# Softmax reciprocals turned on VectorE before being parked in DRAM, so the output scaling becomes contiguous

A Trainium2 kernel in raw Bass, reviewed for correctness before it was run.

## The reference

~~~python
import numpy as np
import jax
import jax.numpy as jnp
def _softmax(x, axis=-1):
    return jax.nn.softmax(x, axis=axis)
def _gelu(x):
    return jax.nn.gelu(x, approximate=True)
def _silu(x):
    return jax.nn.silu(x)
def _sigmoid(x):
    return jax.nn.sigmoid(x)
def _layernorm(x, axis=-1, eps=1e-05):
    m = jnp.mean(x, axis=axis, keepdims=True)
    v = jnp.var(x, axis=axis, keepdims=True)
    return (x - m) / jnp.sqrt(v + eps)
def _scatter_add(tgt, idx, src, axis=0):
    return tgt.at[idx].add(src)
def _segment_sum(src, seg, n):
    return jax.ops.segment_sum(src, seg, n)
kernel_name = 'mk_xattn_ffn_d1_seqx_r8_db92a5'
def setup_inputs(seed: int=0):
    np.random.seed(seed)
    _w = jnp.asarray
    def _rec_inputs():
        import jax
        import jax.numpy as jnp
        _rk = jax.random.key(seed)
        x = -0.0005207 + 1.001 * jax.random.normal(jax.random.fold_in(_rk, 1), (8, 128, 512), jnp.float32)
        _lenS = 128 - jax.random.randint(jax.random.fold_in(_rk, 7), (8,), 0, max(1, 128 // 4) + 1, jnp.int32)
        _lenS2 = 128 - jax.random.randint(jax.random.fold_in(_rk, 8), (8,), 0, max(1, 128 // 4) + 1, jnp.int32)
        _ctx_4096P = jax.random.normal(jax.random.fold_in(_rk, 11), (8, 16, 512), jnp.float32)
        _ctx_4096c = jax.random.dirichlet(jax.random.fold_in(_rk, 511), 0.3 * jnp.ones((16,), jnp.float32), (8, 128))
        _ctx_4096t = jnp.einsum('bsk,bkd->bsd', _ctx_4096c, _ctx_4096P)
        _ctx_4096t = _ctx_4096t * jax.lax.rsqrt(jnp.mean(jnp.square(_ctx_4096t)) + 1e-12) * 0.953939
        ctx_4096 = -0.00010331 + 0.999899 * (_ctx_4096t + 0.3 * jax.random.normal(jax.random.fold_in(_rk, 611), (8, 128, 512), jnp.float32))
        return (x, ctx_4096)
    x, ctx_4096 = _rec_inputs()
    def _L0_xattn_setup():
        import jax, jax.numpy as jnp
        import numpy as np
        import math
        HIDDEN = 512
        N_HEADS = 32
        HEAD_DIM = 128
        N_KV_HEADS = 4
        N_GROUPS = N_HEADS // N_KV_HEADS
        key = jax.random.key(seed)
        ks = jax.random.split(key, 6)
        B, NL, S = (8, 64, 512)
        latents = jax.random.normal(ks[0], (B, NL, HIDDEN), dtype=jnp.float32)
        context = jax.random.normal(ks[1], (B, S, HIDDEN), dtype=jnp.float32)
        scale = 1.0 / math.sqrt(HIDDEN)
        Wq = jax.random.normal(ks[2], (HIDDEN, N_HEADS * HEAD_DIM), dtype=jnp.float32) * scale
        Wk = jax.random.normal(ks[3], (HIDDEN, N_KV_HEADS * HEAD_DIM), dtype=jnp.float32) * scale
        Wv = jax.random.normal(ks[4], (HIDDEN, N_KV_HEADS * HEAD_DIM), dtype=jnp.float32) * scale
        Wo = jax.random.normal(ks[5], (N_HEADS * HEAD_DIM, HIDDEN), dtype=jnp.float32) * scale
        return {'latents': latents, 'context': context, 'Wq': Wq, 'Wk': Wk, 'Wv': Wv, 'Wo': Wo}
    _L0_xattn_all = _L0_xattn_setup()
    _L0_xattn_in = {k: v for k, v in _L0_xattn_all.items() if k in ('Wq', 'Wk', 'Wv', 'Wo')}
    del _L0_xattn_all
    def _L0_ffn_setup():
        import jax, jax.numpy as jnp
        import numpy as np
        @jax.custom_vjp
        def ste_sign(w):
            return jnp.sign(w)
        def _ste_fwd(w):
            return (jnp.sign(w), w)
        def _ste_bwd(w, g):
            mask = ((w > -1) & (w < 1)).astype(g.dtype)
            return (g * mask,)
        ste_sign.defvjp(_ste_fwd, _ste_bwd)
        key = jax.random.key(seed)
        k = jax.random.split(key, 6)
        B, S, H, O, E = (4, 256, 512, 512, 8)
        return {'x': jax.random.normal(k[0], (B, S, H), dtype=jnp.float32), 'weight': jax.random.normal(k[1], (O, H), dtype=jnp.float32) * 0.02, 'bias': jax.random.normal(k[2], (O,), dtype=jnp.float32) * 0.02, 'gate_w': jax.random.normal(k[3], (E, H), dtype=jnp.float32) * 0.02, 'in_channel_scale': jax.random.normal(k[4], (E, H), dtype=jnp.float32), 'out_channel_scale': jax.random.normal(k[5], (E, O), dtype=jnp.float32)}
    _L0_ffn_all = _L0_ffn_setup()
    _L0_ffn_in = {k: v for k, v in _L0_ffn_all.items() if k in ('weight', 'bias', 'gate_w', 'in_channel_scale', 'out_channel_scale')}
    del _L0_ffn_all
    return {'x': x, 'ctx_4096': ctx_4096, 'L0_xattn_Wq': _L0_xattn_in['Wq'], 'L0_xattn_Wk': _L0_xattn_in['Wk'], 'L0_xattn_Wv': _L0_xattn_in['Wv'], 'L0_xattn_Wo': _L0_xattn_in['Wo'], 'L0_ffn_weight': _L0_ffn_in['weight'], 'L0_ffn_bias': _L0_ffn_in['bias'], 'L0_ffn_gate_w': _L0_ffn_in['gate_w'], 'L0_ffn_in_channel_scale': _L0_ffn_in['in_channel_scale'], 'L0_ffn_out_channel_scale': _L0_ffn_in['out_channel_scale']}
def reference(x, ctx_4096, L0_xattn_Wq, L0_xattn_Wk, L0_xattn_Wv, L0_xattn_Wo, L0_ffn_weight, L0_ffn_bias, L0_ffn_gate_w, L0_ffn_in_channel_scale, L0_ffn_out_channel_scale):
    import jax
    import jax.numpy as jnp
    def _L0_xattn_ref(latents, context, Wq, Wk, Wv, Wo):
        import jax, jax.numpy as jnp
        import numpy as np
        import math
        HIDDEN = 512
        N_HEADS = 32
        HEAD_DIM = 128
        N_KV_HEADS = 4
        N_GROUPS = N_HEADS // N_KV_HEADS
        b, q_len, _ = latents.shape
        kv_len = q_len + context.shape[1]
        hidden_states = jnp.concatenate([context, latents], axis=1)
        q = (latents @ Wq).reshape(b, q_len, N_KV_HEADS, N_GROUPS, HEAD_DIM)
        k = (hidden_states @ Wk).reshape(b, kv_len, N_KV_HEADS, HEAD_DIM)
        v = (hidden_states @ Wv).reshape(b, kv_len, N_KV_HEADS, HEAD_DIM)
        scale = 1.0 / math.sqrt(HEAD_DIM)
        scores = jnp.einsum('bqhgd,bkhd->bhgqk', q, k) * scale
        attn = jax.nn.softmax(scores.astype(jnp.float32), axis=-1).astype(q.dtype)
        out = jnp.einsum('bhgqk,bkhd->bqhgd', attn, v)
        out = out.reshape(b, q_len, N_HEADS * HEAD_DIM)
        return out @ Wo
    def _L0_ffn_ref(x, weight, bias, gate_w, in_channel_scale, out_channel_scale):
        import jax, jax.numpy as jnp
        import numpy as np
        @jax.custom_vjp
        def ste_sign(w):
            return jnp.sign(w)
        def _ste_fwd(w):
            return (jnp.sign(w), w)
        def _ste_bwd(w, g):
            mask = ((w > -1) & (w < 1)).astype(g.dtype)
            return (g * mask,)
        ste_sign.defvjp(_ste_fwd, _ste_bwd)
        B, S, H = x.shape
        xf = x.reshape(-1, H)
        router_logits = xf @ gate_w.T
        routing = jax.nn.softmax(router_logits.astype(jnp.float32), axis=1).astype(x.dtype)
        in_scale = routing @ in_channel_scale
        out_scale = routing @ out_channel_scale
        wb = ste_sign(weight)
        out = xf * in_scale @ wb.T * out_scale + bias
        return out.reshape(B, S, -1)
    x = x + _L0_xattn_ref(_layernorm(x, axis=-1), ctx_4096, L0_xattn_Wq, L0_xattn_Wk, L0_xattn_Wv, L0_xattn_Wo)
    x = x + _L0_ffn_ref(_layernorm(x, axis=-1), L0_ffn_weight, L0_ffn_bias, L0_ffn_gate_w, L0_ffn_in_channel_scale, L0_ffn_out_channel_scale)
    return x
_drawn_inputs = setup_inputs
def setup_inputs(seed=0):
    import zlib
    import numpy as np
    out = dict(_drawn_inputs(seed))
    spreads = {}
    factors = {'L0_ffn_bias': 8.0}
    for name, (base, spread) in spreads.items():
        noise = np.random.default_rng([zlib.crc32(name.encode()), seed]).standard_normal(out[name].shape)
        drawn = base * np.exp(spread * noise) if base else spread * noise
        out[name] = jnp.asarray(drawn.astype(out[name].dtype))
    for name, factor in factors.items():
        out[name] = (out[name] * factor).astype(out[name].dtype)
    return out
~~~

## The kernel before

This version passed the check below.

Parts that the change does not touch are left out, as marked.

~~~python
import concourse.bass as bass
from concourse import mybir
from contextlib import ExitStack
HI, LO = 0, 1
TERMS = ((HI, HI), (HI, LO), (LO, HI))
def xattn_ffn(nc, x, ctx, wq, wk, wv, wo, ffn_w, ffn_b, gate_w, in_cs, out_cs, out):
    fp32 = mybir.dt.float32
    f32r = mybir.dt.float32r
    ALU = mybir.AluOpType
    ACT = mybir.ActivationFunctionType
    AX = mybir.AxisListType
    P = 128
    B, T, D = x.shape
    HC = D // P
    HEADS = wq.shape[1] // P
    G = wk.shape[1] // P
    QH = 4
    QUADS = HEADS // G // QH
    KEYS = 2 * T
    KC = KEYS // P
    E = gate_w.shape[0]
    HALF = 4
    NHALF = B // HALF
    UNITS = NHALF * QH
    PRE_UNITS = 2 * B + 2 * G * NHALF
    SCALE = float(P) ** -0.5
    EPS = 1e-5
    OS = 4
    LEAD = 3
    NB = KEYS // 32
    QB = P // 32
    es = ExitStack()
    with es:
        def sb(stack, name, shape, dt=fp32):
            return stack.enter_context(nc.sbuf_tensor(name, shape, dt))
        def sem(name):
            return es.enter_context(nc.semaphore(name))
        k_park = nc.dram_tensor("k_park", (G, P, B, 2, KEYS), fp32).ap()
        v_park = nc.dram_tensor("v_park", (G, P, B, 2, KC, P), fp32).ap()
        p_park = nc.dram_tensor("p_park", (4, QB, P, KC * QH * 32), fp32).ap()
        r_park = nc.dram_tensor("r_park", (4, P * QH), fp32).ap()
        xT = sb(es, "xT", [P, 2, HC, B * T], f32r)
        acc = sb(es, "acc", [P, B, D])
        wq_pair = sb(es, "wq_pair", [P, 2, HC, QH * P], f32r)
        raw_a = sb(es, "raw_a", [P, HC, D])
        raw_b = sb(es, "raw_b", [P, QH, D])
        ident = sb(es, "ident", [P, P])
        y = sb(es, "y", [P, 2, D])
        stats = sb(es, "stats", [P, 2, 6])
        mv = sb(es, "mv", [P, 2 * B, 2])
        vare = sb(es, "vare", [P, 2 * B])
        rstd0 = sb(es, "rstd0", [P, 2 * B])
        nwt = sb(es, "nwt", [P, 2 * B])
        nwt3 = sb(es, "nwt3", [P, 2 * B])
        rstd = sb(es, "rstd", [P, 2 * B])
        neg_half = sb(es, "neg_half", [P, 1])
        gate_raw = sb(es, "gate_raw", [P, D])
        scales = sb(es, "scales", [P, 2, D], f32r)
        nmax = sb(es, "nmax", [P, 2, 2])
        esum = sb(es, "esum", [P, 2, QH])
        rsum = sb(es, "rsum", [P, 2, QH])
        bias_b = sb(es, "bias_b", [P, D])
        gateT = sb(es, "gateT", [P, HC, E])
        with ExitStack() as pre:
            cT = sb(pre, "cT", [P, 2, HC, B * T], f32r)
            wv_pair = sb(pre, "wv_pair", [P, 2, HC, D], f32r)
            craw = sb(pre, "craw", [P, B, D])
            wk_pair = sb(pre, "wk_pair", [P, 2, HC, D], f32r)
            v_stage = sb(pre, "v_stage", [P, 2, G, 2, KC, P], f32r)
            k_stage = sb(pre, "k_stage", [P, 2, HALF, 2, QB, KC, 32], f32r)
        with ExitStack() as att:
            kg = sb(att, "kg", [P, B, 2, KEYS], f32r)
            qT = sb(att, "qT", [P, 2, QH, B * T], f32r)
            wo_pair = sb(att, "wo_pair", [P, 2, QH, D], f32r)
            vg = sb(att, "vg", [P, B, 2, KC, P], f32r)
            prob = sb(att, "prob", [P, 2, 2, KEYS])
            p_turned = sb(att, "p_turned", [P, 2, NB, QH, 32])
            p_high = sb(att, "p_high", [P, QB, KC, QH * 32], f32r)
            r_all = sb(att, "r_all", [P, 2, P, QH])
            p_low = sb(att, "p_low", [P, 2, QB, KC, QH * 32], f32r)
            oT = sb(att, "oT", [P, 2, QH, T], f32r)
            gmin = sb(att, "gmin", [P, 1])
            gbias = sb(att, "gbias", [P, 1])
            gfac = sb(att, "gfac", [P, B])
            gexp = sb(att, "gexp", [P, E])
            gsum = sb(att, "gsum", [P, 1])
            grec = sb(att, "grec", [P, 1])
            route3 = sb(att, "route3", [P, P])
            routeT = sb(att, "routeT", [P, T], f32r)
        with ExitStack() as fin:
            yT = sb(fin, "yT", [P, 2, HC, T])
            oscale = sb(fin, "oscale", [P, OS, D])
        sgnT = wq_pair[:, HI]
        z_pair = wq_pair[:, LO].rearrange("p (n s) (c t) -> p n s c t", n=2, c=HC)
        bank = [es.enter_context(nc.psum_tensor(f"bank{i}", [P, 512], fp32)) for i in range(8)]
        s_bank, t_bank, proj_bank = bank[0:2], bank[2:4], bank[6:8]
        av_bank, wo_bank = bank[4], bank[5]
        router_bank = t_bank * (B // 2)
        oscale_bank = [proj_bank[0]] * B
        prod_bank = [proj_bank[1]] * (B - 2) + [s_bank[0]]
        last_prod = [s_bank[1], av_bank]
        x_in = [sem(f"x_in{b}") for b in range(B)]
        c_in = [sem(f"c_in{b}") for b in range(B)]
        wv_in = [sem(f"wv_in{c}") for c in range(HC)]
        wk_in, wq_in, wo_in, gate_in, bias_in, scales_in = (
            sem(n) for n in ("wk_in", "wq_in", "wo_in", "gate_in", "bias_in", "scales_in"))
        ffn_in = [sem(f"ffn_in{c}") for c in range(HC)]
        k_in = [sem(f"k_in{b}") for b in range(B)]
        v_in = [sem(f"v_in{b}") for b in range(B)]
        v_parked = [sem(f"v_parked{i}") for i in range(2)]
        k_parked = [sem(f"k_parked{i}") for i in range(2)]
        out_stored = sem("out_stored")
        zeroed, const_ready = sem("zeroed"), sem("const_ready")
        scales_hi, scales_ready, route3_zeroed = (
            sem("scales_hi"), sem("scales_ready"), sem("route3_zeroed"))
        wv_hi, wv_lo, wk_hi, wk_lo, wq_hi, wq_lo, wo_hi, wo_lo = (
            sem(n) for n in ("wv_hi", "wv_lo", "wk_hi", "wk_lo", "wq_hi", "wq_lo", "wo_hi", "wo_lo"))
        stats_ready, mv_ready, rstd_ready, rstd_step, y_ready = (
            sem(n) for n in ("stats_ready", "mv_ready", "rstd_ready", "rstd_step", "y_ready"))
        xt_ready, xt_hi, xt_lo, ct_ready, ct_hi, ct_lo = (
            sem(n) for n in ("xt_ready", "xt_hi", "xt_lo", "ct_ready", "ct_hi", "ct_lo"))
        proj_ready, proj_hi, proj_lo = sem("proj_ready"), sem("proj_hi"), sem("proj_lo")
        s_ready, max_ready, exp_ready, turned, p_parked, p_in, r_parked, r_in = (
            [sem(f"{n}{p}") for p in range(2)]
            for n in ("s_ready", "max_ready", "exp_ready", "turned", "p_parked", "p_in", "r_parked",
                      "r_in"))
        rsum_ready, o_scaled = sem("rsum_ready"), sem("o_scaled")
        p_hi, p_lo, av_ready, o_hi, o_lo, wo_ready, wo_free, acc_ready = (
            sem(n) for n in ("p_hi", "p_lo", "av_ready", "o_hi", "o_lo", "wo_ready", "wo_free",
                             "acc_ready"))
        sgn_step, sgn_ready, sgnt_ready, sgnt_copied, gatet_ready, gatet_copied = (
            sem(n) for n in ("sgn_step", "sgn_ready", "sgnt_ready", "sgnt_copied", "gatet_ready",
                             "gatet_copied"))
        yt_ready, yt_copied, logit_ready, gmin_ready, gbias_ready, gexp_ready, route_ready = (
            sem(n) for n in ("yt_ready", "yt_copied", "logit_ready", "gmin_ready", "gbias_ready",
                             "gexp_ready", "route_ready"))
        gsum_ready, grec_ready, gfac_ready = (sem(n) for n in ("gsum_ready", "grec_ready", "gfac_ready"))
        routet_ready, routet_copied, iscale_ready, oscale_ready, oscale_copied = (
            sem(n) for n in ("routet_ready", "routet_copied", "iscale_ready", "oscale_ready",
                             "oscale_copied"))
        route_hi = sem("route_hi")
        z_ready, z_hi, z_lo, ffn_ready, scaled_ready, bias_added, out_ready = (
            sem(n) for n in ("z_ready", "z_hi", "z_lo", "ffn_ready", "scaled_ready", "bias_added",
                             "out_ready"))
        half_ready, half_scaled, half_out = sem("half_ready"), sem("half_scaled"), sem("half_out")
        block = es.enter_context(nc.Block())
        def count(g, per_quad, qd, k):
            return g * (QUADS * per_quad) + (per_quad * qd + k)
        def quad_after(g, qd, k):
            return (g, qd + k) if qd + k < QUADS else (g + 1, qd + k - QUADS)
        def step_after(g, qd, t, k):
            return (g, qd, t + k) if t + k < B else (*quad_after(g, qd, 1), t + k - B)
        def pairs(g, qd, t):
            return g * (QUADS * B // 2) + (B // 2 * qd + t // 2 + 1)
        def head_cols(h):
# ... lines 156 to 162 left out
        def _(sp):
# ... lines 164 to 193 left out
            sp.dma_start(gate_raw[0:E, :], gate_w).then_inc(gate_in, 16)
            sp.dma_start(bias_b[:, :], ffn_b.rearrange("(a n) -> a n", a=1).broadcast_to((P, D))
                         ).then_inc(bias_in, 16)
            for b in range(B):
# ... lines 198 to 203 left out
                    for c in range(HC):
                        load_wq(0, 0, c)
            sp.wait_ge(wk_lo, HC)
            for h in range(QH):
                load_wo(0, 0, h)
            sp.wait_ge(xt_ready, B)
            for part, src in enumerate((in_cs, out_cs)):
                for r in range(3):
                    sp.dma_start(y[32 * r:32 * r + E, part, :], src).then_inc(scales_in, 16)
            for u in range(G * NHALF):
                g, half = divmod(u, NHALF)
                sp.wait_ge(proj_lo, 2 * B + 2 * u + 2)
                sp.dma_start(k_park[g, :, half * HALF:(half + 1) * HALF].rearrange(
                    "p b s k -> p (b s k)"), words(k_stage[:, u % 2]).rearrange("p b s j c k -> p (b s j c k)")
                    ).then_inc(k_parked[u % 2], 16)
            sp.wait_ge(wq_lo, HC)
            for c in range(HC):
                load_wq(0, 1, c)
            for i in range(2):
                sp.wait_ge(v_parked[i], 16 * (B // 2))
                sp.wait_ge(k_parked[i], 16 * (G * NHALF // 2))
            sp.wait_ge(proj_ready, PRE_UNITS)
            def park_p(g, qd, t):
                for p in range(2):
                    sp.wait_ge(turned[p], steps(g, qd, t + 1))
                sp.dma_start(p_park[t % 4].rearrange("i (r j) e -> (i r) (j e)", j=QB),
                             p_turned[:, t % 2].rearrange("p k h q -> p (k h q)")
                             ).then_inc(p_parked[t % 2], 16)
                sp.wait_ge(rsum_ready, steps(g, qd, t + 1))
                sp.dma_start(r_park[t % 4].rearrange("(q h) -> q h", h=QH), rsum[:, t % 2]
                             ).then_inc(r_parked[t % 2], 16)
            def fetch_p(g, qd, t, first=False):
                sp.wait_ge(p_parked[t % 2], 16 * pairs(g, qd, t))
                if not first:
                    sp.wait_ge(av_ready, steps(g, qd, t - 1))
                sp.dma_start(words(p_low[:, t % 2]).rearrange("p i c q -> p i (c q)"),
                             p_park[t % 4].rearrange("i p e -> p i e")).then_inc(p_in[t % 2], 16)
            def fetch_r(g, qd, t, first=False):
                sp.wait_ge(r_parked[t % 2], 16 * pairs(g, qd, t))
                if not first:
                    sp.wait_ge(o_scaled, steps(g, qd, t - 2))
                sp.dma_start(r_all[:, t % 2].rearrange("p q h -> p (q h)"),
                             r_park[t % 4].rearrange("(a n) -> a n", a=1).broadcast_to((P, P * QH))
                             ).then_inc(r_in[t % 2], 16)
            for b in range(LEAD):
                load_k(0, b)
            for b in range(LEAD):
                load_v(0, b)
            park_p(0, 0, 0)
            fetch_p(0, 0, 0, first=True)
            fetch_r(0, 0, 0, first=True)
            park_p(0, 0, 1)
            load_k(0, LEAD)
            load_v(0, LEAD)
            fetch_p(0, 0, 1, first=True)
            def step(g, qd, t, last):
                final = last and qd == QUADS - 1
                first = g == 0 and qd == 0 and t == 0
                if not first and not (final and t + 1 >= B):
                    fetch_p(*step_after(g, qd, t, 1))
                if not (final and t + LEAD - 1 >= B):
                    park_p(*step_after(g, qd, t, LEAD - 1))
                if not (final and t + 1 >= B):
                    fetch_r(*step_after(g, qd, t, 1), first)
                if not final:
                    for h in {1: (0, 1), 5: (2,), 6: (3,)}.get(t, ()):
                        sp.wait_ge(wo_lo, count(g, QH, qd, QH))
                        load_wo(*quad_after(g, qd, 1), h)
                    ng, nqd = quad_after(g, qd, 1)
                    for c in {2: (0, 1), 3: (2,), 4: (3,)}.get(t, ()):
                        sp.wait_ge(wq_lo, count(ng, QH, nqd, QH))
# ... lines 275 to 279 left out
                    for p in range(2):
                        sp.wait_ge(s_ready[p], steps(g, qd, t + 1))
                    sp.wait_ge(av_ready, steps(g, qd, t + 1))
                    load_k(g + 1, t)
                    load_v(g + 1, t)
                if g == 0 and qd == 0 and LEAD + 1 + t < B:
                    load_k(0, LEAD + 1 + t)
                    load_v(0, LEAD + 1 + t)
            def group(g, last):
                for qd in range(QUADS):
                    for t in range(B):
                        step(g, qd, t, last)
            for g in range(G):
                group(g, g == G - 1)
            for b in range(B - 1):
                sp.wait_ge(out_ready, b + 1)
                sp.dma_start(out[b], acc[:, b, :]).then_inc(out_stored, 16)
            for i in range(2):
                cols = slice(i * (D // 2), (i + 1) * (D // 2))
                sp.wait_ge(half_out, i + 1)
                sp.dma_start(out[B - 1][:, cols], acc[:, B - 1, cols]).then_inc(out_stored, 16)
            sp.wait_ge(out_stored, 16 * (B + 1))
        @block.gpsimd
        def _(pool):
            open_loop(pool, p_lo)
            pool.memset(ident[:, :], 0.0).then_inc(zeroed, 1)
            pool.memset(neg_half[:, :], -0.5).then_inc(const_ready, 1)
            pool.memset(scales[:, :, :].bitcast(fp32), 0.0).then_inc(zeroed, 1)
            pool.wait_ge(zeroed, 1)
            pool.affine_select(out=ident[:, :], in_=ident[:, :], compare_op=ALU.not_equal, fill=1.0,
                               base=0, pattern=[[-1, P]], channel_multiplier=1
                               ).then_inc(const_ready, 1)
            def split_lo(pair, raw, c, hi_sem, hi_count, lo_sem):
                pool.wait_ge(hi_sem, hi_count)
                nc.gpsimd.tensor_tensor(pair[:, LO, c, :], raw[:, c, :], pair[:, HI, c, :],
                                        ALU.subtract).then_inc(lo_sem, 1)
            def make_rstd(i):
                sign = 1.0 if i < B else -1.0
                col = slice(i, i + 1)
                pool.wait_ge(mv_ready, i + 1)
                nc.gpsimd.tensor_scalar(vare[:, col], mv[:, i, 1:2], EPS, None, ALU.add
                                        ).then_inc(rstd_step, 1)
                pool.wait_ge(rstd_step, 3 * i + 1)
                nc.gpsimd.tensor_tensor(rstd0[:, col], vare[:, col], neg_half[:, :], ALU.pow
                                        ).then_inc(rstd_step, 1)
                pool.wait_ge(rstd_step, 3 * i + 2)
                nc.gpsimd.tensor_scalar(nwt[:, col], rstd0[:, col], rstd0[:, col], vare[:, col],
                                        ALU.mult, ALU.mult).then_inc(rstd_step, 1)
                pool.wait_ge(rstd_step, 3 * i + 3)
                nc.gpsimd.tensor_scalar(nwt3[:, col], nwt[:, col], -0.5 * sign, 1.5 * sign, ALU.mult,
                                        ALU.add).then_inc(rstd_ready, 1)
                pool.wait_ge(rstd_ready, 2 * i + 1)
                nc.gpsimd.tensor_tensor(rstd[:, col], rstd0[:, col], nwt3[:, col], ALU.mult
                                        ).then_inc(rstd_ready, 1)
            pool.wait_ge(const_ready, 2)
            for b in range(B):
                make_rstd(b)
# ... lines 337 to 340 left out
            def bias_add(b):
                pool.wait_ge(y_ready, B + b + 1)
                nc.gpsimd.tensor_tensor(acc[:, b], acc[:, b], bias_b[:, :], ALU.add
                                        ).then_inc(bias_added, 1)
            def ffn_add(b):
                pool.wait_ge(scaled_ready, b + 1)
                pool.wait_ge(bias_added, b + 1)
                nc.gpsimd.tensor_tensor(acc[:, b], acc[:, b], oscale[:, b % OS], ALU.add
                                        ).then_inc(out_ready, 1)
            def p_rest(g, qd, t):
                pool.wait_ge(p_hi, steps(g, qd, t + 1))
                part = p_low[:, t % 2].rearrange("p i c q -> p (i c q)")
                nc.gpsimd.tensor_tensor(part, part.bitcast(fp32),
                                        p_high[:, :].rearrange("p i c q -> p (i c q)"),
                                        ALU.subtract).then_inc(p_lo, 1)
            def wq_rest(g, qd, h):
                cols = head_cols(h)
                pool.wait_ge(wq_hi, count(g, QH, qd, h + 1))
                nc.gpsimd.tensor_tensor(wq_pair[:, LO, :, cols], raw_a[:, :, cols],
                                        wq_pair[:, HI, :, cols], ALU.subtract).then_inc(wq_lo, 1)
            def wo_rest(g, qd, h):
                pool.wait_ge(wo_hi, count(g, QH, qd, h + 1))
                nc.gpsimd.tensor_tensor(wo_pair[:, LO, h, :], raw_b[:, h, :], wo_pair[:, HI, h, :],
                                        ALU.subtract).then_inc(wo_lo, 1)
            def sgn(c):
                pool.wait_ge(ffn_in[c], 16)
                if c == 0:
                    pool.wait_ge(scales_ready, 1)
                else:
                    pool.wait_ge(sgn_ready, c)
                nc.gpsimd.tensor_scalar(y[:, 0], raw_a[:, c], 0.0, None, ALU.is_lt
                                        ).then_inc(sgn_step, 1)
                pool.wait_ge(sgn_step, 2 * c + 1)
                nc.gpsimd.tensor_scalar(raw_a[:, c], raw_a[:, c], 0.0, None, ALU.is_gt
                                        ).then_inc(sgn_step, 1)
                pool.wait_ge(sgn_step, 2 * c + 2)
                nc.gpsimd.tensor_tensor(raw_a[:, c], raw_a[:, c], y[:, 0], ALU.subtract
                                        ).then_inc(sgn_ready, 1)
# ... lines 379 to 409 left out
            for g in range(G - 1):
                group(g, False)
            pool.memset(route3[:, :], 0.0).then_inc(route3_zeroed, 1)
            pool.wait_ge(bias_in, 16)
            group(G - 1, True)
            make_rstd(2 * B - 1)
            pool.wait_ge(route_ready, B - 1)
            ffn_add(B - 4)
            bias_add(B - 2)
            ffn_add(B - 3)
            pool.wait_ge(route_ready, B)
            bias_add(B - 1)
            ffn_add(B - 2)
        @block.scalar
        def _(act):
# ... lines 425 to 464 left out
            for u in range(G * NHALF):
                if 3 <= u < 6:
                    if u == 3:
                        act.wait_ge(scales_in, 96)
                        act.wait_ge(zeroed, 2)
                    rows = slice(32 * (u - 3), 32 * (u - 3) + E)
                    copy(scales[rows], y[rows]).then_inc(scales_hi, 1)
                if u >= 2:
                    act.wait_ge(k_parked[u % 2], 16 * (u // 2))
                for kc in range(KC):
                    n = 2 * B + 2 * u + kc
                    act.wait_ge(proj_ready, n + 1)
                    copy(k_stage[:, u % 2, :, HI, :, kc, :],
                         proj_bank[n % 2][:, :].rearrange("p (b r j) -> p b j r", b=HALF, j=QB)
                         ).then_inc(proj_hi, 1)
            for i in range(2):
# ... lines 481 to 489 left out
            def exps(g, qd, t, p, first=False):
                act.wait_ge(max_ready[p], steps(g, qd, t + 1))
                act.wait_ge(turned[p], steps(g, qd, t))
                if not first:
                    act.wait_ge(rsum_ready, steps(g, qd, t - 1))
                for j in range(2):
                    h = 2 * p + j
                    ins = nc.scalar.activation(prob[:, p, j], s_bank[p][:, j * KEYS:(j + 1) * KEYS],
                                               ACT.Exp, bias=nmax[:, p, j:j + 1],
                                               accum_out=esum[:, t % 2, h:h + 1])
                ins.then_inc(exp_ready[p], 1)
            def p_half(g, qd, t, first=False):
                act.wait_ge(p_in[t % 2], 16 * pairs(g, qd, t))
                if not first:
                    act.wait_ge(av_ready, steps(g, qd, t))
# ... lines 505 to 521 left out
            def o_half(g, qd, t):
                act.wait_ge(o_scaled, steps(g, qd, t))
                act.wait_ge(wo_ready, steps(g, qd, t))
                copy(oT[:, HI].rearrange("p h (i q) -> p h i q", i=QB),
                     av_bank[:, :].rearrange("p (i h q) -> p h i q", i=QB, h=QH)).then_inc(o_hi, 1)
            def sgn_copy(c):
                act.wait_ge(sgnt_ready, c + 1)
# ... lines 529 to 644 left out
            oscale_copy(B - 1)
        @block.vector
        def _(dve):
            open_loop(dve, *max_ready, rsum_ready, *turned, o_lo, acc_ready)
            def subtract(dst, a, b):
                return nc.vector.tensor_tensor(dst, a, b, ALU.subtract)
            def layer_stats(i, b):
                nc.vector.bn_stats(stats[:, i % 2], acc[:, b, :]).then_inc(stats_ready, 1)
                dve.wait_ge(stats_ready, i + 1)
                nc.vector.bn_aggr(mv[:, i], stats[:, i % 2]).then_inc(mv_ready, 1)
            def layer_norm(i, b):
                dve.wait_ge(rstd_ready, 2 * i + 2)
                nc.vector.tensor_scalar(y[:, i % 2], acc[:, b, :], mv[:, i, 0:1], rstd[:, i:i + 1],
                                        ALU.subtract, ALU.mult).then_inc(y_ready, 1)
            def xt_rest(b):
                dve.wait_ge(xt_hi, b + 1)
# ... lines 661 to 693 left out
                    dve.wait_ge(proj_hi, n + 1)
                    subtract(v_stage[:, b % 2, :, LO, kc, :],
                             proj_bank[n % 2][:, :].rearrange("p (g d) -> p g d", g=G),
                             v_stage[:, b % 2, :, HI, kc, :]).then_inc(proj_lo, 1)
            for u in range(G * NHALF):
                if u == 6:
                    dve.wait_ge(scales_hi, 3)
                    subtract(scales[32:32 + E], y[32:32 + E], scales[32:32 + E]).then_inc(scales_ready, 1)
                for kc in range(KC):
                    n = 2 * B + 2 * u + kc
                    dve.wait_ge(proj_hi, n + 1)
                    subtract(k_stage[:, u % 2, :, LO, :, kc, :],
                             proj_bank[n % 2][:, :].rearrange("p (b r j) -> p b j r", b=HALF, j=QB),
                             k_stage[:, u % 2, :, HI, :, kc, :]).then_inc(proj_lo, 1)
            def q_rest(g, qd, u):
                half, h = divmod(u, QH)
                dve.wait_ge(proj_hi, count(g, UNITS, qd, PRE_UNITS + u + 1))
                cols = slice(half * 512, (half + 1) * 512)
                nc.vector.scalar_tensor_tensor(qT[:, LO, h, cols], proj_bank[u % 2][:, :], SCALE,
                                               qT[:, HI, h, cols], ALU.mult, ALU.subtract
                                               ).then_inc(proj_lo, 1)
            def row_max(g, qd, t, p):
                dve.wait_ge(s_ready[p], steps(g, qd, t + 1))
                nc.vector.tensor_reduce(nmax[:, p], s_bank[p][:, :].rearrange(
                    "p (h k) -> p h k", h=2), AX.X, ALU.max, negate=True).then_inc(max_ready[p], 1)
            def row_recip(g, qd, t, first=False):
                for p in range(2):
                    dve.wait_ge(exp_ready[p], steps(g, qd, t + 1))
                if not first:
                    dve.wait_ge(r_parked[t % 2], 16 * pairs(g, qd, t) - 16)
                nc.vector.reciprocal(rsum[:, t % 2], esum[:, t % 2]).then_inc(rsum_ready, 1)
            def turn(g, qd, t, p, first=False):
                dve.wait_ge(exp_ready[p], steps(g, qd, t + 1))
                if not first:
                    dve.wait_ge(p_parked[t % 2], 16 * pairs(g, qd, t) - 16)
                nc.vector.transpose(
                    p_turned[:, t % 2, :, 2 * p:2 * p + 2, :].rearrange("p k h q -> p h k q"),
                    prob[:, p].rearrange("p h (k e) -> p h k e", e=32)).then_inc(turned[p], 1)
            def accumulate(g, qd, t):
                dve.wait_ge(wo_ready, steps(g, qd, t + 1))
                nc.vector.tensor_tensor(acc[:, t], wo_bank[:, :], acc[:, t], ALU.add
                                        ).then_inc(acc_ready, 1)
            def o_scale(g, qd, t):
                dve.wait_ge(av_ready, steps(g, qd, t + 1))
                dve.wait_ge(r_in[t % 2], 16 * pairs(g, qd, t))
                o = av_bank[:, :].rearrange("p (i h q) -> p i h q", i=QB, h=QH)
                nc.vector.tensor_tensor(o, o, r_all[:, t % 2].rearrange("p (i q) h -> p i h q", i=QB),
                                        ALU.mult).then_inc(o_scaled, 1)
            def o_rest(g, qd, t):
                dve.wait_ge(o_hi, steps(g, qd, t + 1))
                subtract(oT[:, LO].rearrange("p h (i q) -> p h i q", i=QB),
                         av_bank[:, :].rearrange("p (i h q) -> p h i q", i=QB, h=QH),
                         oT[:, HI].rearrange("p h (i q) -> p h i q", i=QB)).then_inc(o_lo, 1)
            def ffn_stats(b):
                dve.wait_ge(acc_ready, steps(G - 1, QUADS - 1, b + 1))
                layer_stats(B + b, b)
            def z_make(b):
                dve.wait_ge(iscale_ready, b + 1)
                nc.vector.tensor_tensor(router_bank[b][:, :], router_bank[b][:, :],
                                        yT[:, b % 2].rearrange("p c t -> p (c t)"), ALU.mult
                                        ).then_inc(z_ready, 1)
            def z_rest(b):
                dve.wait_ge(z_hi, b + 1)
                subtract(z_pair[:, b % 2, LO],
                         router_bank[b][:, :].rearrange("p (c t) -> p c t", c=HC),
                         z_pair[:, b % 2, HI]).then_inc(z_lo, 1)
            def gate_max(b):
                dve.wait_ge(logit_ready, b + 1)
                nc.vector.tensor_reduce(gmin[:, :], router_bank[b][:, 0:E], AX.X, ALU.min
                                        ).then_inc(gmin_ready, 1)
                dve.wait_ge(gmin_ready, b + 1)
                dve.wait_ge(rstd_ready, 2 * (B + b) + 2)
                if b >= 1:
                    dve.wait_ge(gexp_ready, b)
                nc.vector.tensor_scalar(gbias[:, :], gmin[:, :], rstd[:, B + b:B + b + 1], -1.0, ALU.mult,
                                        ALU.mult).then_inc(gbias_ready, 1)
            def gate_route(b):
                dve.wait_ge(gexp_ready, b + 1)
                if b >= 1:
                    dve.wait_ge(routet_ready, b)
                blocks = route3[:, :].bitcast(f32r).rearrange("p (r e) -> p r e", r=4)
                nc.vector.tensor_scalar(blocks[:, 0:2, 0:E],
                                        gexp[:, :].unsqueeze(1).to_broadcast([P, 2, E]),
                                        1.0, None, ALU.mult).then_inc(route_hi, 1)
                dve.wait_ge(route_hi, b + 1)
                subtract(blocks[:, 2, 0:E], gexp[:, :], blocks[:, 0, 0:E]).then_inc(route_ready, 1)
            def gate_factor(b):
                nc.vector.tensor_reduce(gsum[:, :], gexp[:, :], AX.X, ALU.add).then_inc(gsum_ready, 1)
                dve.wait_ge(gsum_ready, b + 1)
                nc.vector.reciprocal(grec[:, :], gsum[:, :]).then_inc(grec_ready, 1)
                dve.wait_ge(grec_ready, b + 1)
                nc.vector.tensor_scalar(gfac[:, b:b + 1], grec[:, :], grec[:, :],
                                        rstd[:, B + b:B + b + 1], ALU.mult, ALU.mult
                                        ).then_inc(gfac_ready, 1)
            def ffn_scale(b):
                dve.wait_ge(ffn_ready, b + 1)
                dve.wait_ge(oscale_copied, b + 1)
                nc.vector.tensor_tensor(oscale[:, b % OS], prod_bank[b][:, :], oscale[:, b % OS], ALU.mult
                                        ).then_inc(scaled_ready, 1)
            def last_out(b, i):
# ... lines 794 to 796 left out
                product = last_prod[i][:, 0:D // 2]
                nc.vector.tensor_tensor(product, product, oscale[:, b % OS, cols], ALU.mult
                                        ).then_inc(half_scaled, 1)
                dve.wait_ge(half_scaled, i + 1)
                dve.wait_ge(bias_added, B)
                nc.vector.tensor_tensor(acc[:, b, cols], product, acc[:, b, cols], ALU.add
                                        ).then_inc(half_out, 1)
            def step(g, qd, t, last):
# ... lines 805 to 823 left out
                if t >= 2:
                    gate_max(t - 2)
                if t >= 3:
                    z_rest(t - 3)
                o_rest(g, qd, t)
                if t + LEAD < B:
                    row_max(g, qd, t + LEAD, 0)
                if t >= 2:
                    gate_route(t - 2)
                if t + LEAD < B:
                    row_max(g, qd, t + LEAD, 1)
                    turn(g, qd, t + LEAD, 0)
                if t >= 2:
                    gate_factor(t - 2)
                if t >= 3:
                    ffn_scale(t - 3)
                if t + LEAD < B:
                    turn(g, qd, t + LEAD, 1)
                    row_recip(g, qd, t + LEAD)
            def group(g, last):
                for qd in range(QUADS):
                    if last and qd == QUADS - 1:
                        dve.wait_ge(route3_zeroed, 1)
                    for t in range(B):
                        if last and qd == QUADS - 1 and t > 0:
                            final_step(t)
                        else:
                            step(g, qd, t, last)
            for u in range(QH):
                q_rest(0, 0, u)
            for t in range(LEAD):
                row_max(0, 0, t, 0)
                row_max(0, 0, t, 1)
                turn(0, 0, t, 0, first=t < 2)
                turn(0, 0, t, 1, first=t < 2)
                row_recip(0, 0, t, first=t < 2)
                q_rest(0, 0, QH + t)
            q_rest(0, 0, QH + LEAD)
            for g in range(G - 1):
                group(g, False)
            group(G - 1, True)
            accumulate(G - 1, QUADS - 1, B - 1)
            z_make(B - 3)
            ffn_stats(B - 1)
            gate_max(B - 2)
            z_rest(B - 3)
            gate_route(B - 2)
            gate_factor(B - 2)
            ffn_scale(B - 3)
            z_make(B - 2)
            gate_max(B - 1)
            z_rest(B - 2)
            gate_route(B - 1)
            gate_factor(B - 1)
            z_make(B - 1)
            z_rest(B - 1)
            ffn_scale(B - 2)
# ... lines 881 to 883 left out
        def _(pe):
# ... lines 885 to 970 left out
            def attend(g, qd, t):
# ... lines 972 to 976 left out
                for vs, ps in ((HI, p_high), (LO, p_high), (HI, p_low[:, t % 2])):
                    if n == 2 * KC:
                        pe.wait_ge(p_lo, steps(g, qd, t + 1))
                    for kc in range(KC):
                        last = nc.tensor.matmul(av_bank[:, :], vg[:, t, vs, kc, :], ps[:, :, kc, :],
                                                start=(n == 0), stop=(n == 3 * KC - 1))
                        n += 1
# ... lines 984 to 1135 left out
_INS = ["x", "ctx_4096", "L0_xattn_Wq", "L0_xattn_Wk", "L0_xattn_Wv", "L0_xattn_Wo", "L0_ffn_weight",
        "L0_ffn_bias", "L0_ffn_gate_w", "L0_ffn_in_channel_scale", "L0_ffn_out_channel_scale"]
def kernel(**inputs):
# ... lines 1139 to 1143 left out
    for name in _INS:
        a = np.ascontiguousarray(inputs[name])
        arrays[f"in_{name}"] = a
        args.append(nc.dram_tensor(f"in_{name}", a.shape, mybir.dt.from_np(a.dtype),
                                   kind="ExternalInput").ap())
    args.append(nc.dram_tensor("out_y", arrays["in_x"].shape, mybir.dt.float32,
                               kind="ExternalOutput").ap())
    xattn_ffn(nc, *args)
    result = run_bass_kernel_spmd(nc, [arrays], core_ids=[0])
    return result.results[0]["out_y"]
~~~

## The change

The reciprocals of the softmax row sums reach every partition through DRAM in the same (block, head, query) order that the attention output bank uses. Each step now writes the reciprocals into the first columns of a zeroed 32-wide tile and turns its 32x32 blocks on VectorE. Four small DMAs park the four useful rows of each block. The broadcast fetch and the multiply over `av_bank` then run over plain contiguous rows, with a new semaphore `r_ready` telling the sync engine that a turned tile is ready.

~~~diff
--- before.py
+++ after.py
@@ -37,9 +37,9 @@
             return es.enter_context(nc.semaphore(name))
         k_park = nc.dram_tensor("k_park", (G, P, B, 2, KEYS), fp32).ap()
         v_park = nc.dram_tensor("v_park", (G, P, B, 2, KC, P), fp32).ap()
         p_park = nc.dram_tensor("p_park", (4, QB, P, KC * QH * 32), fp32).ap()
-        r_park = nc.dram_tensor("r_park", (4, P * QH), fp32).ap()
+        r_park = nc.dram_tensor("r_park", (4, QB, QH, 32), fp32).ap()
         xT = sb(es, "xT", [P, 2, HC, B * T], f32r)
         acc = sb(es, "acc", [P, B, D])
         wq_pair = sb(es, "wq_pair", [P, 2, HC, QH * P], f32r)
         raw_a = sb(es, "raw_a", [P, HC, D])
@@ -57,9 +57,10 @@
         gate_raw = sb(es, "gate_raw", [P, D])
         scales = sb(es, "scales", [P, 2, D], f32r)
         nmax = sb(es, "nmax", [P, 2, 2])
         esum = sb(es, "esum", [P, 2, QH])
-        rsum = sb(es, "rsum", [P, 2, QH])
+        rsum = sb(es, "rsum", [P, 2, 32])
+        r_turned = sb(es, "r_turned", [P, 2, 32])
         bias_b = sb(es, "bias_b", [P, D])
         gateT = sb(es, "gateT", [P, HC, E])
         with ExitStack() as pre:
             cT = sb(pre, "cT", [P, 2, HC, B * T], f32r)
@@ -75,9 +76,9 @@
             vg = sb(att, "vg", [P, B, 2, KC, P], f32r)
             prob = sb(att, "prob", [P, 2, 2, KEYS])
             p_turned = sb(att, "p_turned", [P, 2, NB, QH, 32])
             p_high = sb(att, "p_high", [P, QB, KC, QH * 32], f32r)
-            r_all = sb(att, "r_all", [P, 2, P, QH])
+            r_all = sb(att, "r_all", [P, 2, P * QH])
             p_low = sb(att, "p_low", [P, 2, QB, KC, QH * 32], f32r)
             oT = sb(att, "oT", [P, 2, QH, T], f32r)
             gmin = sb(att, "gmin", [P, 1])
             gbias = sb(att, "gbias", [P, 1])
@@ -123,9 +124,9 @@
         s_ready, max_ready, exp_ready, turned, p_parked, p_in, r_parked, r_in = (
             [sem(f"{n}{p}") for p in range(2)]
             for n in ("s_ready", "max_ready", "exp_ready", "turned", "p_parked", "p_in", "r_parked",
                       "r_in"))
-        rsum_ready, o_scaled = sem("rsum_ready"), sem("o_scaled")
+        rsum_ready, r_ready, o_scaled = sem("rsum_ready"), sem("r_ready"), sem("o_scaled")
         p_hi, p_lo, av_ready, o_hi, o_lo, wo_ready, wo_free, acc_ready = (
             sem(n) for n in ("p_hi", "p_lo", "av_ready", "o_hi", "o_lo", "wo_ready", "wo_free",
                              "acc_ready"))
         sgn_step, sgn_ready, sgnt_ready, sgnt_copied, gatet_ready, gatet_copied = (
@@ -228,23 +229,24 @@
                     sp.wait_ge(turned[p], steps(g, qd, t + 1))
                 sp.dma_start(p_park[t % 4].rearrange("i (r j) e -> (i r) (j e)", j=QB),
                              p_turned[:, t % 2].rearrange("p k h q -> p (k h q)")
                              ).then_inc(p_parked[t % 2], 16)
-                sp.wait_ge(rsum_ready, steps(g, qd, t + 1))
-                sp.dma_start(r_park[t % 4].rearrange("(q h) -> q h", h=QH), rsum[:, t % 2]
-                             ).then_inc(r_parked[t % 2], 16)
+                sp.wait_ge(r_ready, steps(g, qd, t + 1))
+                for i in range(QB):
+                    sp.dma_start(r_park[t % 4, i], r_turned[32 * i:32 * i + QH, t % 2]
+                                 ).then_inc(r_parked[t % 2], 16)
             def fetch_p(g, qd, t, first=False):
                 sp.wait_ge(p_parked[t % 2], 16 * pairs(g, qd, t))
                 if not first:
                     sp.wait_ge(av_ready, steps(g, qd, t - 1))
                 sp.dma_start(words(p_low[:, t % 2]).rearrange("p i c q -> p i (c q)"),
                              p_park[t % 4].rearrange("i p e -> p i e")).then_inc(p_in[t % 2], 16)
             def fetch_r(g, qd, t, first=False):
-                sp.wait_ge(r_parked[t % 2], 16 * pairs(g, qd, t))
+                sp.wait_ge(r_parked[t % 2], 16 * QB * pairs(g, qd, t))
                 if not first:
                     sp.wait_ge(o_scaled, steps(g, qd, t - 2))
-                sp.dma_start(r_all[:, t % 2].rearrange("p q h -> p (q h)"),
-                             r_park[t % 4].rearrange("(a n) -> a n", a=1).broadcast_to((P, P * QH))
+                sp.dma_start(r_all[:, t % 2],
+                             r_park[t % 4].rearrange("(a i) h q -> a (i h q)", a=1).broadcast_to((P, P * QH))
                              ).then_inc(r_in[t % 2], 16)
             for b in range(LEAD):
                 load_k(0, b)
             for b in range(LEAD):
@@ -304,8 +306,9 @@
             open_loop(pool, p_lo)
             pool.memset(ident[:, :], 0.0).then_inc(zeroed, 1)
             pool.memset(neg_half[:, :], -0.5).then_inc(const_ready, 1)
             pool.memset(scales[:, :, :].bitcast(fp32), 0.0).then_inc(zeroed, 1)
+            pool.memset(rsum[:, :, :], 0.0).then_inc(zeroed, 1)
             pool.wait_ge(zeroed, 1)
             pool.affine_select(out=ident[:, :], in_=ident[:, :], compare_op=ALU.not_equal, fill=1.0,
                                base=0, pattern=[[-1, P]], channel_multiplier=1
                                ).then_inc(const_ready, 1)
@@ -718,11 +721,13 @@
                     "p (h k) -> p h k", h=2), AX.X, ALU.max, negate=True).then_inc(max_ready[p], 1)
             def row_recip(g, qd, t, first=False):
                 for p in range(2):
                     dve.wait_ge(exp_ready[p], steps(g, qd, t + 1))
+                nc.vector.reciprocal(rsum[:, t % 2, 0:QH], esum[:, t % 2]).then_inc(rsum_ready, 1)
+                dve.wait_ge(rsum_ready, steps(g, qd, t + 1))
                 if not first:
-                    dve.wait_ge(r_parked[t % 2], 16 * pairs(g, qd, t) - 16)
-                nc.vector.reciprocal(rsum[:, t % 2], esum[:, t % 2]).then_inc(rsum_ready, 1)
+                    dve.wait_ge(r_parked[t % 2], 16 * QB * (pairs(g, qd, t) - 1))
+                nc.vector.transpose(r_turned[:, t % 2], rsum[:, t % 2]).then_inc(r_ready, 1)
             def turn(g, qd, t, p, first=False):
                 dve.wait_ge(exp_ready[p], steps(g, qd, t + 1))
                 if not first:
                     dve.wait_ge(p_parked[t % 2], 16 * pairs(g, qd, t) - 16)
@@ -735,11 +740,10 @@
                                         ).then_inc(acc_ready, 1)
             def o_scale(g, qd, t):
                 dve.wait_ge(av_ready, steps(g, qd, t + 1))
                 dve.wait_ge(r_in[t % 2], 16 * pairs(g, qd, t))
-                o = av_bank[:, :].rearrange("p (i h q) -> p i h q", i=QB, h=QH)
-                nc.vector.tensor_tensor(o, o, r_all[:, t % 2].rearrange("p (i q) h -> p i h q", i=QB),
-                                        ALU.mult).then_inc(o_scaled, 1)
+                nc.vector.tensor_tensor(av_bank[:, :], av_bank[:, :], r_all[:, t % 2], ALU.mult
+                                        ).then_inc(o_scaled, 1)
             def o_rest(g, qd, t):
                 dve.wait_ge(o_hi, steps(g, qd, t + 1))
                 subtract(oT[:, LO].rearrange("p h (i q) -> p h i q", i=QB),
                          av_bank[:, :].rearrange("p (i h q) -> p h i q", i=QB, h=QH),
@@ -848,8 +852,9 @@
                         if last and qd == QUADS - 1 and t > 0:
                             final_step(t)
                         else:
                             step(g, qd, t, last)
+            dve.wait_ge(zeroed, 3)
             for u in range(QH):
                 q_rest(0, 0, u)
             for t in range(LEAD):
                 row_max(0, 0, t, 0)
~~~

## The check

The check is the build for the chip, then a run in the instruction-level simulator with its race detector on. The run must end, and the outputs must be finite and agree with the reference within bounds. The ways it can end:

A. it passes
B. a data race: two accesses to the same memory (SBUF, PSUM or DRAM) that nothing orders, a PSUM bank conflict among them
C. a semaphore race: a wait that different increments can meet, or an increment or clear that is not ordered with a wait and can change what the wait sees
D. deadlock or hang: instructions wait on each other for ever, whether the build finds the cycle, the simulator stops, or the run times out
E. NaN or inf turns up in an output or on the way
F. wrong values: finite, but they differ from the reference by more than the check allows
G. a read of memory that was never written or still holds another tile's data, or an access out of bounds
H. the build refuses the kernel: no space, an operand or instruction that the hardware rules do not allow, or a check of the builder such as low-precision accumulation
I. the chip stops the program with an error

## The review, before the run

**Layout.** `rsum[p, h]` with p = 32i+q becomes `r_turned[32i+h, q]`. Rows `32*i:32*i+QH` fill `r_park[t%4, i]` as (h, q). Flattened as (i h q), this matches the `"p (i h q)"` order of `av_bank`. Safe.

**Uninitialised reads.** Columns 4..31 of `rsum` are zeroed by the pool memset, and DVE waits `zeroed >= 3` before its first attention work. ScalarE's `zeroed >= 2` still covers the first two in-order memsets. Safe.

**Space.** `rsum` and `r_turned` add about 480 bytes per partition. The attention phase comes to about 211.7 KB of about 212,800 bytes. Tight but it fits.

**`r_parked`.** Four DMAs of 16 give 64 per park. `fetch_r` waits `16 * QB * pairs`, and the transpose waits `16 * QB * (pairs - 1)` before overwriting `r_turned[t%2]`. In SP order, `fetch_r(t)` precedes `park_p(t+2)`, so a later park cannot meet an earlier wait. Safe.

**DRAM and `r_all` reuse.** The four `r_park` slots and the two `r_all` halves are ordered through `o_scaled`, `r_in` and `turned`, as before. Safe.

**Reciprocal to transpose.** This same-engine read-after-write has its wait, `dve.wait_ge(rsum_ready, steps(g, qd, t + 1))`. `rsum` reuse across steps is a write after read on VectorE, ordered by the next step's wait on `rsum_ready`.

**`r_ready`: least trust.** The definitions of `steps` and `open_loop` are left out, but the unchanged code fixes their meaning.

- `o_half(t)` must follow `o_scale(t)`, and its only wait for that is `act.wait_ge(o_scaled, steps(g, qd, t))`. With one `o_scaled` increment per step, `steps(g, qd, t)` must be 16g + 8qd + t + 1.
- `fetch_r` agrees: `steps(g, qd, t - 2)` then means that `o_scale(t-2)` is done.
- `o_scaled` is absent from `open_loop(dve, *max_ready, rsum_ready, *turned, o_lo, acc_ready)`.
- The semaphores in that list are waited with `steps(..., t + 1)` for step t, so `open_loop` must give each of them one initial increment.

`r_ready` is waited in the opened style, `sp.wait_ge(r_ready, steps(g, qd, t + 1))`. The change does not add it to `open_loop`. Its only increment is the one on the transpose, so park t waits for transpose t+1.

Trace from the start:

- `park_p(0,0,0)` needs 2 and `park_p(0,0,1)` needs 3. The DVE prologue makes three transposes. The third needs only park 0, whose p DMA goes out before the wait and whose r DMAs follow at count 2. These pass.
- At SP step t, `park_p(t+2)` needs transpose t+3, made at the end of DVE step t. That DVE step needs `fetch_r(t)`, `fetch_p(t)`, K for batch t+3 and the parks of t+1. SP issued all of them by the end of step t-1. The pipeline loses overlap but moves.
- There are 4 groups × 2 quads × 8 batches = 64 transposes. The last park, `park_p(3,1,7)`, is issued at SP step (3,1,5). It waits for steps(3,1,8) = 48 + 8 + 8 + 1 = 65. The count stops at 64.

SP therefore blocks for ever before `fetch_r(3,1,6)`. DVE then waits on `r_in[0]` in `o_scale(3,1,6)`. PE, ScalarE and Pool run dry behind it, and the final stores, queued after that point on SP, never issue.

The extra delay only strengthens ordering before that point, so no earlier race is expected. Adding `r_ready` to `open_loop`, or waiting for `steps(g, qd, t)`, would close the gap.

Chances: A 6%, B 3%, C 2%, D 85%, E 0.5%, F 1%, G 0.5%, H 1.5%, I 0.5%.

Forecast: D

## The result

The version deadlocked.

~~~text
DeadlockException: Deadlock detected!
simulate(): machine quiescent with 22 timeline(s) still parked — deadlock:
  core 0 I-1261: parked on SemWait { wait: SyncWait { sync_type: semaphore, id: 195, ant_name: Some("r_ready"), wait_mode: sem_ge_imm, wait_value: Some(65), wait_reg: None }, receive_overhead_ns: 0 }
  core 0 I-1742: parked on SemWait { wait: SyncWait { sync_type: semaphore, id: 197, ant_name: Some("p_hi"), wait_mode: sem_ge_imm, wait_value: Some(65), wait_reg: None }, receive_overhead_ns: 35 }
  core 0 I-1744: parked on DeviceAcquire { device: Engine { engine: Pool, component: WAIT_STAGE }, role: OTHER, parts: DeviceParts { mask: 65535, mode: 0 } }
  core 0 I-1746: parked on DeviceAcquire { device: Engine { engine: Pool, component: WAIT_STAGE }, role: OTHER, parts: DeviceParts { mask: 65535, mode: 0 } }
  core 0 I-1748: parked on DeviceAcquire { device: Engine { engine: Pool, component: WAIT_STAGE }, role: OTHER, parts: DeviceParts { mask: 65535, mode: 0 } }
  core 0 I-1750: parked on DeviceAcquire { device: Engine { engine: Pool, component: WAIT_STAGE }, role: OTHER, parts: DeviceParts { mask: 65535, mode: 0 } }
  core 0 I-1752: parked on DeviceAcquire { device: Engine { engine: Pool, component: WAIT_STAGE }, role: OTHER, parts: DeviceParts { mask: 65535, mode: 0 } }
  core 0 I-1754: parked on DeviceAcquire { device: Engine { engine: Pool, component: WAIT_STAGE }, role: OTHER, parts: DeviceParts { mask: 65535, mode: 0 } }
  core 0 I-1756: parked on DeviceAcquire { device: Engine { engine: Pool, component: WAIT_STAGE }, role: OTHER, parts: DeviceParts { mask: 65535, mode: 0 } }
  core 0 I-3417: parked on SemWait { wait: SyncWait { sync_type: semaphore, id: 196, ant_name: Some("o_scaled"), wait_mode: sem_ge_imm, wait_value: Some(63), wait_reg: None }, receive_overhead_ns: 4 }
  core 0 I-5358: parked on SemWait { wait: SyncWait { sync_type: semaphore, id: 192, ant_name: Some("r_in0"), wait_mode: sem_ge_imm, wait_value: Some(512), wait_reg: None }, receive_overhead_ns: 7 }
  core 0 I-5360: parked on DeviceAcquire { device: Engine { engine: DVE, component: WAIT_STAGE }, role: OTHER, parts: DeviceParts { mask: 65535, mode: 0 } }
  core 0 I-5363: parked on DeviceAcquire { device: Engine { engine: DVE, component: WAIT_STAGE }, role: OTHER, parts: DeviceParts { mask: 65535, mode: 0 } }
  core 0 I-9574: parked on DeviceAcquire { device: Engine { engine: PE, component: WAIT_STAGE }, role: OTHER, parts: DeviceParts { mask: 65535, mode: 0 } }
[cut]
~~~

## The repair

A later version passed the same check. Against the failing version:

~~~diff
--- before.py
+++ after.py
@@ -642,19 +642,19 @@
             routet_copy(B - 2)
             z_half(B - 2)
             gate_exp(B - 1)
             oscale_copy(B - 2)
             routet_copy(B - 1)
             z_half(B - 1)
             oscale_copy(B - 1)
         @block.vector
         def _(dve):
-            open_loop(dve, *max_ready, rsum_ready, *turned, o_lo, acc_ready)
+            open_loop(dve, *max_ready, rsum_ready, r_ready, *turned, o_lo, acc_ready)
             def subtract(dst, a, b):
                 return nc.vector.tensor_tensor(dst, a, b, ALU.subtract)
             def layer_stats(i, b):
                 nc.vector.bn_stats(stats[:, i % 2], acc[:, b, :]).then_inc(stats_ready, 1)
                 dve.wait_ge(stats_ready, i + 1)
                 nc.vector.bn_aggr(mv[:, i], stats[:, i % 2]).then_inc(mv_ready, 1)
             def layer_norm(i, b):
                 dve.wait_ge(rstd_ready, 2 * i + 2)
                 nc.vector.tensor_scalar(y[:, i % 2], acc[:, b, :], mv[:, i, 0:1], rstd[:, i:i + 1],
~~~

## Why

The change moves the park's wait to a new semaphore and keeps the old number. Before, SP waited `sp.wait_ge(rsum_ready, steps(g, qd, t + 1))`, and `rsum_ready` stands in `open_loop(dve, *max_ready, rsum_ready, *turned, o_lo, acc_ready)`. After, it waits `sp.wait_ge(r_ready, steps(g, qd, t + 1))`. `r_ready` gets one increment per step, on `nc.vector.transpose(r_turned[:, t % 2], rsum[:, t % 2]).then_inc(r_ready, 1)`, and is not in that list.

The bodies of `steps` and `open_loop` are left out. The log fixes `steps`, taking QUADS = 2 and B = 8.
- ScalarE is parked on `o_scaled` with value 63. `o_half(t)` waits for `steps(g, qd, t)`, and `steps(3, 1, 6)` = 48 + 8 + 6 + 1 = 63.
- DVE is parked on `r_in0` with value 512. `o_scale` waits for `16 * pairs(g, qd, t)`, and `pairs(3, 1, 6)` = 24 + 4 + 3 + 1 = 32, so 512.
- SP is parked on `r_ready` with value 65, which is `steps(3, 1, 8)`: the wait inside `park_p(3, 1, 7)`.

There are 4 groups × 2 quads × 8 batches = 64 transposes, so a count that starts at 0 cannot reach 65.

Code order shows who waits for whom.
- On DVE, the last transpose, for (3,1,7), belongs to trip 4 of the last quad, where `t + LEAD` is 7. DVE stands later than that, at `o_scale(3, 1, 6)`, so every transpose has been issued and none is left.
- On SP, trip (3,1,5) issues `fetch_p(3, 1, 6)`, then `park_p(3, 1, 7)`, then `fetch_r(3, 1, 6)`. SP stops in the middle one, so the fetch that would raise `r_in0` to 512 never goes out.
- DVE waits for SP's fetch, and ScalarE's `o_half(3, 1, 6)` waits for DVE. The Pool wait on `p_hi` for 65 fits `p_rest(3, 1, 7)`, because `fetch_p(3, 1, 7)` belongs to SP trip (3,1,6).

The root is not a cycle but a wait that no remaining instruction can meet.

Earlier parks passed because they waited for one transpose too many and that transpose existed. SP trip t parks t+2, while DVE trip t makes transpose t+3. The surplus ran out only at the last step.

The repair changes one line: `open_loop(dve, *max_ready, rsum_ready, r_ready, *turned, o_lo, acc_ready)`. The opening increment makes the count after transpose t equal to `steps(g, qd, t + 1)`. The park of t then waits for exactly its own transpose, and the last wait finds 1 + 64 = 65. The repaired version passed, so this is a cure. The layout, the zeroing of `rsum`, the four small DMAs and the `r_parked` arithmetic are unchanged by it and were not at fault. Waiting for `steps(g, qd, t)` instead would match the count as well; not run.

The evidence leaves some things open. The final value of `r_ready` is not printed, the log is cut, and the parked PE instruction cannot be named from the code shown. That `open_loop` gives one increment is inferred from the counts and from the repair's success.

## On a chip

The chip would hang too, because SP's wait asks for a 65th increment and the program contains 64. This rests on the code's counts and on the Trainium skill's "Debugging Trainium Hangs", which lists unsatisfiable semaphore waits among the causes of kernel hangs; no chip run is shown.

## The review in hindsight

The forecast and the cause were both right. The deciding step was to recover the meaning of `steps` from unchanged code. `act.wait_ge(o_scaled, steps(g, qd, t))` must follow one increment per step, and `o_scaled` is not opened. In the printed code, semaphores that are opened are waited with `t + 1` where the increment of step t itself is meant. Set against the `open_loop` list, that showed `r_ready` one increment short.

The review then followed the shortfall to the end of the program instead of expecting an early stop. It predicted the wait for 65 in the last park, the missing `fetch_r(3,1,6)` and DVE's wait on `r_in[0]`. The log shows the values 65 and 512 on those semaphores. The lines it called safe were left alone by the repair, which passed.

## What to carry to other kernels

When a wait is moved to a new semaphore, carry over its starting count as well as its number. If the old semaphore got an opening increment, the new one needs it too, or the wait value must drop by one. Compare the largest value any wait asks for with the total of increments over the whole program: here 65 against 64. A wait that is one too high can pass on every trip where the producer runs ahead and fail only on the last, so trace the end of the loops as well as the start.
